# A change to a kernel

A Trainium2 kernel in Tile for eight cores. Each change is traced through the code before it is run; then its result is given, and at the end why.

## The inputs

From the reference program:

~~~python
kernel_name = 'mk_sandwich_d1_jaxref_r8_21e0ab'
~~~

The reference program's inputs, by name, type and shape, before any split over the cores:

~~~text
L0_attn_x: bfloat16 [4, 1024, 128]
L0_attn_Wq: bfloat16 [128, 128]
L0_attn_bq: bfloat16 [128]
L0_attn_Wk: bfloat16 [128, 128]
L0_attn_bk: bfloat16 [128]
L0_attn_Wv: bfloat16 [128, 128]
L0_attn_bv: bfloat16 [128]
L0_attn_Wo: bfloat16 [128, 128]
L0_attn_bo: bfloat16 [128]
L0_ffn_Wq: bfloat16 [128, 128]
L0_ffn_bq: bfloat16 [128]
L0_ffn_Wk: bfloat16 [128, 128]
L0_ffn_bk: bfloat16 [128]
L0_ffn_Wv: bfloat16 [128, 128]
L0_ffn_bv: bfloat16 [128]
L0_ffn_Wo: bfloat16 [128, 128]
L0_ffn_bo: bfloat16 [128]
L0_ffn_ln1_g: bfloat16 [128]
L0_ffn_ln1_b: bfloat16 [128]
L0_ffn_ln2_g: bfloat16 [128]
L0_ffn_ln2_b: bfloat16 [128]
L0_ffn_gate_w: bfloat16 [128, 8]
L0_ffn_gate_b: bfloat16 [8]
L0_ffn_W1: bfloat16 [8, 128, 512]
L0_ffn_b1: bfloat16 [8, 512]
L0_ffn_W2: bfloat16 [8, 512, 128]
L0_ffn_b2: bfloat16 [8, 128]
~~~

## The kernel

This version passes the check below. Parts that the changes do not touch are left out, as marked.

~~~python
import contextlib
import math
import ml_dtypes
import numpy as np
import concourse.bass as bass
from concourse import mybir
F32 = mybir.dt.float32
BF16 = mybir.dt.bfloat16
ALU = mybir.AluOpType
ACTF = mybir.ActivationFunctionType
ET = mybir.EngineType
I32 = mybir.dt.int32
GROUPS = [list(range(8))]
NB = 2
T = 1024
NQ = 256
KT = 8
H = 16
# ... lines 19 to 21 left out
NEG = -1.0e30
# ... lines 23 to 27 left out
def _tables():
# ... lines 29 to 31 left out
    for r in range(4):
# ... lines 33 to 38 left out
        for kt in range(KT):
            for j, i in enumerate(order):
                p = 128 * kt + i
                pos[r, 0, kt * 128 + j] = -(p // 64) * 64
                pos[r, 1, kt * 128 + j] = -(p % 64)
    aug = np.zeros((3, 256), np.float32)
    cb = np.zeros((128, 640), np.float32)
    cb[0:2, 512:640] = -1.0
    cb[:, 0:128] = np.eye(128)
    for g in range(2):
        for h in range(8):
            for d in range(DH):
                cb[g * 64 + h * 8 + d, 128 + g * 128 + 16 * h + d] = 1.0
# ... lines 52 to 57 left out
    s64 = 2.0 ** (-(2.0 ** -(math.log2(H) - 3)))
    slopes = np.array([s64 * s64 ** i for i in range(H)], np.float32)
# ... lines 60 to 72 left out
    return perm.astype(bf), pos.astype(bf), aug.astype(bf), cb.astype(bf), cf
def kernel(tc, ins, outs):
# ... lines 75 to 86 left out
    with contextlib.ExitStack() as es:
        cp = es.enter_context(tc.sbuf_pool(name="const", bufs=1))
        wp = es.enter_context(tc.sbuf_pool(name="work", bufs=2))
        sm = es.enter_context(tc.sbuf_pool(name="small", bufs=4))
        pp = es.enter_context(tc.sbuf_pool(name="probs", bufs=5))
        ps = es.enter_context(tc.psum_pool(name="ps", bufs=3))
# ... lines 93 to 98 stand in the diff
        ck = Clk()
        def spend(c):
            ck.ct = max(ck.ct, ck.now) + c
        class Timed:
            def __init__(self, eng, cost):
                self.eng, self.cost = eng, cost
            def __getattr__(self, name):
# ... lines 106 to 108 left out
                def call(*a, **k):
# ... lines 110 to 112 left out
                    spend(self.cost(name, ap))
# ... lines 114 to 121 left out
            return (66 + (n / 2 if n > 1024 else n)) / 960 + 0.03
        def gcost(name, ap):
            return 0.8 + 0.1 * ap.free_size() if ap.free_size() <= 16 else 0.5 + ap.free_size() * 0.002
        V_, GT = Timed(nc.vector, vcost), Timed(nc.gpsimd, gcost)
        G_, P_, A_ = nc.gpsimd, nc.tensor, nc.scalar
        def pe(c):
# ... lines 128 to 140 stand in the diff
            return t[:, 0:288].rearrange("p (q h c) -> p q h c", q=2, h=H)
        xt = [cp.tile([128, KT, 128], BF16, name=f"xt{b}") for b in range(NB)]
        def load_x(eng, b, hh):
            eng.dma_start(out=xt[b][:, 4 * hh : 4 * hh + 4, :],
                          in_=x[b, 512 * hh : 512 * hh + 512, :].rearrange("(k p) d -> p k d", p=128))
        warm = cp.tile([128, 8], F32, name="warm")
        zt = cp.tile([128, 512], BF16, name="zt")
        posr = cp.tile([128, T], BF16, name="posr")
        augK = cp.tile([128, 2, 8, 16], BF16, name="augK")
        augQ = cp.tile([128, 2, 8, 16], BF16, name="augQ")
        V_.memset(warm[:], 1.0)
        V_.memset(zt[:], 0.0)
        V_.memset(posr[:], 0.0)
        V_.memset(augK[:], 0.0)
        V_.memset(augQ[:], 0.0)
        A_.activation(out=warm[:, 0:1], in_=warm[:, 1:2], func=ACTF.Sqrt)
        hot = S("hot")
        for _ in range(11):
            P_.matmul(hot[:, 0:512], lhsT=zt[:, 0:128], rhs=zt[:], start=True, stop=True)
# ... lines 160 to 164 left out
        nc.sync.dma_start(out=posr[0:4, :], in_=pos_d[bass.ds(r_s, 1), :, :].rearrange("a p f -> (a p) f"))
        load_x(nc.sync, 0, 1)
        wr = {l + n: cp.tile([128, 128], BF16, name=l + n) for l in "af" for n in ("Wq", "Wk", "Wv", "Wo")}
        cb = cp.tile([128, 640], BF16, name="cb")
        cf = cp.tile([128, 20], F32, name="cf")
        A_.dma_start(out=wr["aWk"][:], in_=A("Wk")[:, :])
        A_.dma_start(out=wr["aWq"][:], in_=A("Wq")[:, :])
        A_.dma_start(out=cf[:], in_=cf_d[:, :])
        A_.dma_start(out=cb[:], in_=cb_d[:, :])
        G_.dma_start(out=augK[0:3, :, :, :].rearrange("p g h s -> p (g h s)"), in_=aug_d[:, :])
        G_.dma_start(out=augK[3:4, :, :, 0:8], in_=A("bk")[:].rearrange("(o g h d) -> o g h d", o=1, g=2, h=8))
        G_.dma_start(out=augQ[3:4, :, :, 0:8], in_=A("bq")[:].rearrange("(o g h d) -> o g h d", o=1, g=2, h=8))
        G_.dma_start(out=wr["aWv"][:], in_=A("Wv")[:, :])
# ... lines 178 to 186 left out
        bcs = {}
# ... lines 188 to 192 left out
        xo = [cp.tile([128, 2, 128], BF16, name=f"xo{b}") for b in range(NB)]
# ... lines 194 to 199 left out
        for n, v in [("fbo", Fi("bo")), ("l1g", Fi("ln1_g")), ("l1b", Fi("ln1_b")),
                     ("l2g", Fi("ln2_g")), ("l2b", Fi("ln2_b"))]:
# ... lines 202 to 214 left out
        ident = cb[:, 0:128]
        negm = perm[:, 128:160]
        wpad = {l + n: cp.tile([128, 2, 8, 16], BF16, name=f"{l}{n}p") for l in "af" for n in ("Wq", "Wk")}
        maskf = cp.tile([128, 8, NQ], BF16, name="maskf")
# ... lines 219 to 221 left out
        V = [[cp.tile([128, KT, H, 9], BF16, name=f"V{l}{b}") for b in range(NB)] for l in range(2)]
        Pd = {k: cp.tile([128, H, 128], BF16, name=f"Pd{k}") for k in (1, 2, 3)}
        for n in ("aWk", "aWq"):
            V_.memset(wpad[n][:], 0.0)
        G_.memset(V[0][0][:, :, :, 8:9], 1.0)
        G_.memset(mhalf[:], -0.5)
        G_.memset(ebase[:], math.e)
        def pad_w(n):
            V_.tensor_copy(wpad[n][:, :, :, 0:8], wr[n][:].rearrange("p (g h d) -> p g h d", g=2, h=8))
        def stats(src, n):
            st = sm.tile([128, 8, 6], F32, tag="st", name="st")
            mv = sm.tile([128, 8, 2], F32, tag="mv", name="mv")
            for i in range(n):
                V_.bn_stats(out=st[:, i, :], in_=src(i))
            for i in range(n):
                V_.bn_aggr(out=mv[:, i, :], in_=st[:, i, :])
            return mv
        def rstd(mv, n, act=False):
            ve = sm.tile([128, 8], F32, tag="ve", name="ve")
            V_.tensor_scalar(out=ve[:, 0:n], in0=mv[:, 0:n, 1], scalar1=EPS, scalar2=None, op0=ALU.add)
            rs = sm.tile([128, 8], F32, tag="rs", name="rs")
            if act:
                sd = sm.tile([128, 8], F32, tag="sd", name="sd")
                A_.activation(out=sd[:, 0:n], in_=ve[:, 0:n], func=ACTF.Sqrt)
                V_.reciprocal(rs[:, 0:n], sd[:, 0:n])
            else:
                GT.tensor_tensor(out=rs[:, 0:n], in0=ve[:, 0:n], in1=mhalf[:, 0:n], op=ALU.pow)
# ... lines 249 to 259 stand in the diff
            return t[:].rearrange("p g h s -> p (g h s)")
        class St:
            pass
        def new_state(l, b):
            s = St()
            s.l, s.b = l, b
            s.Kp = wp.tile([128, 2, T], BF16, tag="Kp", name="Kp")
            s.qp = wp.tile([128, 2, NQ], BF16, tag="qp", name="qp")
            s.Qm = wp.tile([128, 2, 8, NQ], BF16, tag="Qm", name="Qm")
            s.mk = sm.tile([128, 2, 2], F32, tag="mk", name="mk")
            s.mq = sm.tile([128, 2, 2], F32, tag="mq", name="mq")
            s.V = V["af".index(l)][b]
            return s
        def mm_k(s, dst, g, kT, c0, n, stop_aug=False):
            P_.matmul(dst, lhsT=flat(wpad[s.l + "Wk"])[:, 128 * g : 128 * g + 128], rhs=kT[:, c0 : c0 + n],
                      start=True, stop=s.l == "f", skip_group_check=True)
            if s.l == "a":
                P_.matmul(dst, lhsT=flat(augK)[:, 128 * g : 128 * g + 128], rhs=posr[:, c0 : c0 + n], start=False, stop=True,
                          skip_group_check=True)
        def ev_k(s, eng, src, g, c0, n):
            o = s.Kp[:, g, c0 : c0 + n]
            if s.l == "f":
                V_.tensor_scalar(out=o, in0=src, scalar1=kbf[:, g : g + 1], scalar2=None, op0=ALU.add)
            elif eng is A_:
                A_.activation(out=o, in_=src, func=ACTF.Copy)
            else:
                eng.tensor_copy(o, src)
        def mm_q(s, dst, g, qT, c0, n, first):
            P_.matmul(dst, lhsT=flat(wpad[s.l + "Wq"])[:, 128 * g : 128 * g + 128], rhs=qT, start=first, stop=s.l == "f",
                      skip_group_check=True)
            if s.l == "a":
                P_.matmul(dst, lhsT=flat(augQ)[:, 128 * g : 128 * g + 128], rhs=posr[:, 0:n], start=False, stop=True,
                          skip_group_check=True)
        def ev_q(s, src, g, c0, n):
            b = cf[:, g : g + 1] if s.l == "a" else qbf[:, g : g + 1]
            V_.tensor_scalar(out=s.qp[:, g, c0 : c0 + n], in0=src, scalar1=SCALE, scalar2=b, op0=ALU.mult, op1=ALU.add)
        def mask_q(s, g, c0, n, eng=None):
            (eng or V_).tensor_tensor(out=s.Qm[:, g, :, c0 : c0 + n], in0=s.qp[:, g, c0 : c0 + n].unsqueeze(1).to_broadcast((128, 8, n)),
                                      in1=maskf[:, :, c0 : c0 + n], op=ALU.mult)
        def mm_v(s, dst, kT, kts):
            for i, kt in enumerate(kts):
                P_.matmul(dst[:, 128 * i : 128 * i + 128], lhsT=kT[:, 128 * kt : 128 * kt + 128], rhs=wr[s.l + "Wv"][:],
                          start=(i % 4 == 0), stop=True, skip_group_check=True)
        def ev_v(s, src, kts):
            n = len(kts)
            V_.tensor_copy(s.V[:, kts[0] : kts[0] + n, :, 0:8], src[:, 0 : 128 * n].rearrange("p (k h d) -> p k h d", k=n, h=H))
        def absmax(dst, src):
            V_.tensor_reduce(out=dst, in_=src, axis=AX, op=ALU.max, apply_absolute_value=True)
        def guard(s, qts, nk, pooled, mid_work=None):
            c0, nq = 128 * qts[0], 128 * len(qts)
            mb = sm.tile([128, 2], F32, tag="mb", name="mb")
            if pooled:
                mkk = sm.tile([128, 2], F32, tag="mkk", name="mkk")
# ... lines 313 to 315 left out
            V_.tensor_tensor(out=mb[:], in0=s.mq[:, qts[0], :], in1=mkk[:] if pooled else mkk, op=ALU.mult)
            yield
            bp = M("bp")
            for g in range(2):
                P_.matmul(bp[0:1, 8 * g : 8 * g + 8], lhsT=mb[:, g : g + 1], rhs=cf[:, 11:19], start=(g == 0), stop=True,
# ... lines 321 to 324 left out
            bm = sm.tile([1, 1], F32, tag="bm", name="bm")
            V_.reduce_max(bm[:], bp[0:1, 0:16], axis=AX)
            fl = sm.tile([1, 1], I32, tag="fl", name="fl")
            V_.tensor_scalar(out=fl[:], in0=bm[:], scalar1=SAFE, scalar2=None, op0=ALU.is_gt)
            spend(0.1)
            yield
            rv = nc.values_load(fl[0:1, 0:1], engines=(ET.PE, ET.DVE), min_val=0, max_val=1)
            keep = ck.ct
            with tc.If(rv > 0, preferred_fallthrough_block=False):
                for qt in qts:
                    true_max(s, qt, nk)
                for g in range(2):
                    mask_q(s, g, c0, nq)
            ck.ct = keep
            spend(0.8)
# ... lines 340 to 346 stand in the diff
                pq = M("pq")
                po = wp.tile([128, 4, 32], BF16, tag="po", name="po")
                V_.tensor_copy(po[:], posr[:].rearrange("p (k c) -> p k c", c=128)[:, 4 * qt : 4 * qt + 4, 0:32])
                P_.matmul(pq[:, 0:1], lhsT=po[:].rearrange("p k c -> p (k c)"),
# ... lines 351 to 373 stand in the diff
            for g in range(2):
                mt = M("mt")
                P_.matmul(mt[:, 0:128], lhsT=flat(Mexp)[:, 128 * g : 128 * g + 128], rhs=ident, start=True, stop=True)
                V_.tensor_tensor(out=s.qp[:, g, qs], in0=s.qp[:, g, qs], in1=mt[:, 0:128], op=ALU.add)
        def transp_x(xn, tp):
            for i in range(4):
                P_.transpose(tp[:, 128 * i : 128 * i + 128], xn[:, i, :], perm[:, 0:128])
        def drain(gen):
            for _ in gen:
                pass
        def own(xT, hh, n):
            return xT[:].rearrange("p (k c) -> p k c", c=128)[:, 4 * hh : 4 * hh + n, 0:32]
        def act(eng_cost, **k):
            A_.activation(**k)
            ck.now += eng_cost
            ck.ct = max(ck.ct, ck.now)
# ... lines 390 to 394 left out
        xT0 = wp.tile([128, T], BF16, tag="xT", name="xT")
        xn0 = [wp.tile([128, 4, 128], BF16, tag="xn", name="xn") for _ in range(2)]
        mv0 = stats(lambda i: xt[0][:, i, :], 4)
        rs0 = rstd(mv0, 4, True)
        A_.activation(out=warm[:, 2:3], in_=warm[:, 1:2], func=ACTF.Exp)
        for i in range(4):
            norm(xn0[0][:, i, :], xt[0][:, i, :], mv0, rs0, i)
        mv1 = stats(lambda i: xt[0][:, 4 + i, :], 4)
# ... lines 403 to 409 stand in the diff
        kps = S("kps")
        for g in range(2):
            mm_k(s0, kps[:, 512 * g : 512 * g + 512], g, xT0[:], 0, 512)
        for g in range(2):
            A_.activation(out=s0.qp[:, g, 0:128], in_=qps[:, 128 * g : 128 * g + 128], func=ACTF.Identity,
                          bias=cf[:, g : g + 1], scale=SCALE)
        for g in range(2):
            ev_k(s0, A_, kps[:, 512 * g : 512 * g + 512], g, 0, 512)
        vps = S("vps")
        mm_v(s0, vps, xT0, range(0, 4))
        mask_q(s0, 1, 0, 128, G_)
        absmax(s0.mk[:, 0, 0:1], kps[:, 0:512])
        absmax(s0.mq[:, 0, :], s0.qp[:, :, 0:128])
        absmax(s0.mk[:, 0, 1:2], kps[:, 512:1024])
        drain(guard(s0, [0], 512, False, lambda: mask_q(s0, 0, 0, 128)))
        ev_v(s0, vps, range(0, 4))
        for k in (1, 2, 3):
            G_.memset(Pd[k][:, :, 0 : 32 * k], 0.0)
        G_.memset(V[0][1][:, :, :, 8:9], 1.0)
        G_.memset(Mexp[:], 0.0)
        V_.tensor_copy(maskf[:, :, 128:256], cf[:, 3:11].unsqueeze(2).to_broadcast((128, 8, 128)))
        ck.now = ck.ct = 0.0
        def prep1_second():
            s, xT = s0, xT0
            for i in range(4):
                norm(xn0[1][:, i, :], xt[0][:, 4 + i, :], mv1, rs1, i)
            yield
# ... lines 437 to 443 stand in the diff
                mm_q(s, qps[:, 128 * g : 128 * g + 128], g, own(xT, 1, 4), 128, 128, g == 0)
            pe(0.2)
            for g in (1, 0):
                ev_q(s, qps[:, 128 * g : 128 * g + 128], g, 128, 128)
            mask_q(s, 1, 128, 128, G_)
            yield
            kps = S("kps")
            for g in range(2):
                mm_k(s, kps[:, 512 * g : 512 * g + 512], g, xT[:], 512, 512)
            for g in range(2):
                act(0.48, out=s.Kp[:, g, 512:1024], in_=kps[:, 512 * g : 512 * g + 512], func=ACTF.Copy)
            mask_q(s, 0, 128, 128)
            for g in range(2):
# ... lines 457 to 491 stand in the diff
            xns = []
            for hh in range(2):
                mv = stats(lambda i: xt[b][:, 4 * hh + i, :], 4)
                rs = rstd(mv, 4)
                ck.ct -= 1.2
                xn = wp.tile([128, 4, 128], BF16, tag="xn", name="xn")
                for i in range(4):
# ... lines 499 to 514 stand in the diff
        b1c = cp.tile([128, 32], F32, name="b1c")
        cols = cp.tile([128, 8], BF16, name="cols")
        bo_bc = {}
        def consts():
            for n in ("fWk", "fWq"):
                V_.memset(wpad[n][:], 0.0)
                pad_w(n)
            for b in range(NB):
                G_.memset(V[1][b][:, :, :, 8:9], 1.0)
            tb = Mb("tb")
            P_.transpose(tb[:, 0:8], rows[:], ident[0:8, 0:8])
            P_.transpose(tb[:, 8:40], b1r[:], ident[0:32, 0:32])
            pe(0.1)
            V_.tensor_copy(cols[:, 0:4], tb[:, 0:4])
            V_.tensor_copy(b1c[:], tb[:, 8:40])
            yield
            bp = M("bpc")
            for g in range(2):
                P_.matmul(bp[:, 8 * g : 8 * g + 4], lhsT=cb[:, 128 + 128 * g : 256 + 128 * g], rhs=cols[:, 0:4],
                          start=(g == 0), stop=True, skip_group_check=True)
            pe(0.1)
            bpv = bp[:, 0:16].rearrange("p (g v) -> p g v", g=2)
            V_.tensor_scalar(out=qbf[:], in0=bpv[:, :, 1], scalar1=SCALE, scalar2=None, op0=ALU.mult)
            V_.tensor_scalar(out=kbf[:], in0=bpv[:, :, 2], scalar1=cf[:, 2:3], scalar2=None, op0=ALU.add)
            for li, l in enumerate("af"):
                bvb = cp.tile([128, 128], BF16, name="bvb" + l)
                V_.tensor_copy(bvb[:], cols[:, 3 * li : 3 * li + 1].to_broadcast((128, 128)))
                yield
                bps = M("bps")
                P_.matmul(bps[:, 0:128], lhsT=bvb[:], rhs=wr[l + "Wo"][:], start=True, stop=True)
                pe(0.1)
                t = cp.tile([128, 128], F32, name="bo_bc" + l)
                V_.tensor_tensor(out=t[:], in0=bps[:, 0:128], in1=bcs[l + "bo"][:], op=ALU.add)
                bo_bc[l] = t
                yield
        x1 = [cp.tile([128, 2, 128], F32, name=f"x1{b}") for b in range(NB)]
        y0 = [cp.tile([128, 2, 128], F32, name=f"y0{b}") for b in range(NB)]
        y0T = [cp.tile([128, NQ], BF16, name=f"y0T{b}") for b in range(NB)]
        yall = [cp.tile([128, 8, NQ], BF16, name=f"yall{b}") for b in range(NB)]
        ysel = [cp.tile([128, 4, NQ], BF16, name=f"ysel{b}") for b in range(NB)]
        accs = {}
        heads = {}
        def post_head(key):
            acc = accs[key]
            rden = sm.tile([128, 2, H], F32, tag="rden", name="rden")
            V_.reciprocal(rden[:], acc[:, :, :, 8])
            O = heads[key] = wp.tile([128, 2, H, 8], BF16, tag="O", name="O")
            V_.tensor_tensor(out=O[:], in0=acc[:, :, :, 0:8], in1=rden[:].unsqueeze(3).to_broadcast((128, 2, H, 8)), op=ALU.mult)
        def post(l, b, dst):
            O = heads[l, b]
            yield
            tp = Mb("tp")
            for q in range(2):
                P_.transpose(tp[:, 128 * q : 128 * q + 128], O[:, q, :, :].rearrange("p h d -> p (h d)"), ident)
            pe(0.15)
            OT = wp.tile([128, 256], BF16, tag="OT", name="OT")
            V_.tensor_copy(OT[:], tp[:, 0:256])
            yield
            aps = M("aps")
            for q in range(2):
                P_.matmul(aps[:, 128 * q : 128 * q + 128], lhsT=OT[:, 128 * q : 128 * q + 128], rhs=wr[l + "Wo"][:],
# ... lines 576 to 584 stand in the diff
                P_.transpose(tp[:, 128 * q : 128 * q + 128], yb[:, q, :], ident)
            pe(0.15)
            V_.tensor_copy(dst, tp[:, 0:256])
# ... lines 588 to 608 stand in the diff
        cw = [cp.tile([128, 2, NE], F32, name=f"cw{b}") for b in range(NB)]
        zacc = [cp.tile([128, 2, 128], F32, name=f"z{b}") for b in range(NB)]
# ... lines 611 to 622 stand in the diff
                P_.matmul(gp[:, 8 * q : 8 * q + 8], lhsT=hT[:, NQ * b + 128 * q : NQ * b + 128 * q + 128], rhs=gw[:],
                          start=(q == 0), stop=True, skip_group_check=True)
            pe(0.1)
            lg = sm.tile([128, 2, NE], F32, tag="lg", name="lg")
            V_.tensor_tensor(out=lg[:], in0=gp[:, 0:16].rearrange("p (q e) -> p q e", q=2),
                             in1=gb[:].unsqueeze(1).to_broadcast((128, 2, NE)), op=ALU.add)
            top = sm.tile([128, 2, 8], F32, tag="top", name="top")
            ex = sm.tile([128, 2, NE], F32, tag="ex", name="ex")
            for q in range(2):
                V_.max(top[:, q, :], lg[:, q, :])
            V_.tensor_tensor(out=ex[:], in0=lg[:], in1=top[:, :, 0:1].to_broadcast((128, 2, NE)), op=ALU.subtract)
            ee = sm.tile([128, 2, NE], F32, tag="ee", name="ee")
            GT.tensor_tensor(out=ee[:].rearrange("p q e -> p (q e)"), in0=ebase[:], in1=ex[:].rearrange("p q e -> p (q e)"),
                             op=ALU.pow)
            sel = sm.tile([128, 2, NE], F32, tag="sel", name="sel")
            V_.tensor_tensor(out=sel[:], in0=lg[:], in1=top[:, :, 1:2].to_broadcast((128, 2, NE)), op=ALU.is_ge)
            den = sm.tile([128, 2], F32, tag="den", name="den")
            V_.reduce_sum(den[:], ee[:], axis=AX)
            V_.reciprocal(den[:], den[:])
            V_.tensor_tensor(out=sel[:], in0=sel[:], in1=ee[:], op=ALU.mult)
            V_.tensor_tensor(out=cw[b][:], in0=sel[:], in1=den[:].unsqueeze(2).to_broadcast((128, 2, NE)), op=ALU.mult)
            cwb = sm.tile([128, 2, NE], BF16, tag="cwb", name="cwb")
            V_.tensor_copy(cwb[:], cw[b][:])
            yield
            ctp = Mb("ctp")
            for q in range(2):
                P_.transpose(ctp[0:8, 128 * q : 128 * q + 128], cwb[:, q, :], ident)
            pe(0.15)
            cT = sm.tile([8, 256], BF16, tag="cT", name="cT")
            V_.tensor_copy(cT[:], ctp[0:8, 0:256])
            yield
            zp = M("zp")
            for q in range(2):
                P_.matmul(zp[:, 128 * q : 128 * q + 128], lhsT=cT[:, 128 * q : 128 * q + 128], rhs=b2[:],
# ... lines 657 to 673 stand in the diff
            ov = out.rearrange("(g b) (q p r) d -> b g q p r d", b=2, q=2, r=4)
            for g in range(2):
                for q in range(2):
                    (nc.sync if (q == 0 or b == 0) else nc.scalar).dma_start(out=ov[b, g, q], in_=fall[b][:, q, 4 * g : 4 * g + 4, :])
            yield
        def pv(s, acc, Pap, kt, q, h, first):
            P_.matmul(acc[:, q, h, :], lhsT=Pap, rhs=s.V[:, kt, h, :], start=first, stop=True, skip_group_check=True)
        def get_acc(key):
            if key not in accs:
                accs[key] = accv(newacc())
                return True
            return False
        def units1(b):
            key = ("a", b)
            for q in range(2):
                for kt in range(4 * q + 4):
                    k = max(0, kt - 4 * q)
                    lo = 32 * k
                    hs = 8 if k <= 1 else 16
                    for h0 in range(0, H, hs):
                        yield unit1(key, q, kt, k, lo, hs, h0, kt >= 4 * q)
        def unit1(key, q, kt, k, lo, hs, h0, diag):
# ... lines 696 to 699 left out
            def qk():
                s = st[key]
                u.s = S()
                u.sv = u.s[:, 0 : hs * w].rearrange("p (h c) -> p h c", c=w)
                nb = 512 // w
                for i in range(hs):
                    h = h0 + i
                    g = h // 8
                    P_.matmul(u.sv[:, i, c0 : c0 + m], lhsT=s.Kp[:, g, 128 * kt : 128 * kt + 128],
                              rhs=s.Qm[:, g, h % 8, 128 * q + lo : 128 * q + 128],
                              start=(i % nb == 0), stop=True, skip_group_check=True)
                if diag:
                    for i in range(0, hs, nb):
                        n = min(nb, hs - i)
                        P_.matmul(u.sv[:, i : i + n, c0 : c0 + 32], lhsT=ident, rhs=negm.unsqueeze(1).to_broadcast((128, n, 32)),
                                  start=False, stop=True, skip_group_check=True)
            def exp():
# ... lines 717 to 722 stand in the diff
            u.qk, u.exp, u.pv = qk, exp, dopv
            u.w = (hs * m + 61) / 1200.0
            u.need = key
            return u
        def units2(b):
            for kt in range(KT):
                for h0 in range(0, H, 4):
                    yield unit2(("f", b), kt, h0)
        def unit2(key, kt, h0):
            u = St()
            def qk():
                s = st[key]
                u.s = S()
                u.sv = u.s[:].rearrange("p (h c) -> p h c", c=NQ)
                for i in range(4):
                    h = h0 + i
                    P_.matmul(u.sv[:, i, :], lhsT=s.Kp[:, h // 8, 128 * kt : 128 * kt + 128], rhs=s.Qm[:, h // 8, h % 8, :],
                              start=(i % 2 == 0), stop=True, skip_group_check=True)
            def exp():
# ... lines 742 to 747 stand in the diff
                        pv(st[key], accs[key], u.P[:, i, 128 * q : 128 * q + 128], kt, q, h0 + i, first and i == 0 and q == 0)
            u.qk, u.exp, u.pv = qk, exp, dopv
# ... lines 750 to 755 stand in the diff
            for f0 in range(0, 4, nf):
                yield unit_moe(e, t0, n, f0, nf, box, need)
        def unit_moe(e, t0, n, f0, nf, box, need):
            u = St()
            nt = n // 128
            def qk():
                u.s = S()
                u.sv = u.s[:].rearrange("p (f c) -> p f c", c=n)
                for i in range(nf):
                    f = f0 + i
                    P_.matmul(u.sv[:, i, :], lhsT=w1[:, e, 128 * f : 128 * f + 128], rhs=hT[:, t0 : t0 + n],
                              start=(i * n % 512 == 0), stop=True, skip_group_check=True)
            def exp():
                u.g1 = pp.tile([128, nf, n], BF16, tag="P", name="g1")
                for i in range(nf):
                    f = f0 + i
# ... lines 772 to 783 stand in the diff
                        V_.scalar_tensor_tensor(out=z, in0=box.yp[:, 128 * t : 128 * t + 128], scalar=cw[tt // 2][:, tt % 2, e : e + 1],
                                                in1=z, op0=ALU.mult, op1=ALU.add)
            u.qk, u.exp, u.pv = qk, exp, dopv
# ... lines 787 to 796 stand in the diff
            units.extend(us)
            return len(units) - 1
        e0 = add(units1(0))
        e1 = add(units1(1))
        e2 = add(units2(0))
        e3 = add(units2(1))
        for e in range(4):
            add(units_moe(e, 0, NQ, "early"))
        for e in range(4, 8):
            e4 = add(units_moe(e, 0, 2 * NQ, "all"))
        for e in range(4):
            e5 = add(units_moe(e, NQ, NQ, "late"))
        def qk_hold(key):
            return key
# ... lines 811 to 832 stand in the diff
                    next(side[0])
                except StopIteration:
                    side.pop(0)
        def drain_to(key):
            while key not in done and side:
                try:
                    next(side[0])
                except StopIteration:
                    side.pop(0)
                ck.now = max(ck.now, ck.ct)
        def ensure(u):
            if u.need == ("a", 0):
                if u.q1:
                    drain_to("a0b")
            else:
                drain_to(u.need)
# ... lines 849 to 852 left out
        for i in range(-LOOK, n + 1):
# ... lines 854 to 856 left out
            if 0 <= i < n:
                units[i].exp()
            if 0 <= i - 1 < n:
                units[i - 1].pv()
                side.extend(after(i - 1))
# ... lines 862 to 866 stand in the diff
~~~

## The check

Each version is built for the chip and then run in the instruction-level simulator with its race detector on. The run must end, and the outputs must be finite and agree with the reference within bounds. A version can fail by a data race, a semaphore race, a deadlock, NaN or inf, wrong values, a read of memory that it has not written, or a refusal by the build. The simulator fills memory that was never written with NaN and refuses most reads of bytes that still belong to an earlier tile. Tile gives a tile its slot at its first write; tiles of one tag take their slots in the order in which the code first writes them, while other ready work may be reordered; a deadlock over slots is found when the kernel is built.

## Change 1, to the kernel above

~~~diff
--- before.py
+++ after.py
@@ -93,6 +93,7 @@
         pa = es.enter_context(tc.psum_pool(name="pacc", bufs=1))
         pm = es.enter_context(tc.psum_pool(name="pmisc", bufs=1))
         es.enter_context(tc.manual_schedule())
+        done = {("v", "a", 0, 3)}
         class Clk:
             now = 0.0
             ct = 0.0
@@ -128,13 +129,10 @@
             spend(c + 0.3)
         def S(name="s"):
             return ps.tile([128, 1024], F32, tag="s", name=name)
-        misc = pm.tile([128, 2, 256], F32, name="misc")
-        turn = [0]
         def M(name="m"):
-            turn[0] ^= 1
-            return misc[:, turn[0], :]
+            return pm.tile([128, 512], F32, tag="m", name=name)
         def Mb(name="mb"):
-            return M().bitcast(BF16)
+            return pm.tile([128, 1024], BF16, tag="m", name=name)
         def newacc():
             return pa.tile([128, 512], F32, tag="acc", name="acc")
         def accv(t):
@@ -249,11 +247,6 @@
             return rs
         def norm(dst, src, mv, rs, i, eng=None):
             (eng or V_).tensor_scalar(out=dst, in0=src, scalar1=mv[:, i, 0:1], scalar2=rs[:, i : i + 1], op0=ALU.subtract, op1=ALU.mult)
-        def layernorm(src, dst):
-            mv = stats(lambda i: src[:, i, :], 2)
-            rs = rstd(mv, 2)
-            for q in range(2):
-                norm(dst[:, q, :], src[:, q, :], mv, rs, q)
         def bc2(t):
             return t[:].unsqueeze(1).to_broadcast((128, 2, 128))
         def flat(t):
@@ -340,7 +333,7 @@
             yield
         def true_max(s, qt, nk):
             qs = slice(128 * qt, 128 * qt + 128)
-            mx = sm.tile([128, 4, H], F32, tag="mx", name="mx")
+            mx = sm.tile([128, 2, H], F32, tag="mx", name="mx")
             neg = None
             if s.l == "a":
                 neg = wp.tile([128, T], F32, tag="neg", name="neg")
@@ -351,23 +344,23 @@
                           rhs=cb[:, 512:513], start=True, stop=True)
                 pqs = sm.tile([128, 1], F32, tag="pqs", name="pqs")
                 V_.tensor_copy(pqs[:], pq[:, 0:1])
-                for c in range(nk // 256):
+                for c in range(nk // 512):
                     pk = M("pk")
-                    P_.matmul(pk[:], lhsT=cb[:, 512:640], rhs=posr[:, 256 * c : 256 * c + 256], start=True, stop=True)
-                    V_.tensor_scalar(out=neg[:, 256 * c : 256 * c + 256], in0=pk[:], scalar1=pqs[:, 0:1], scalar2=NEG,
+                    P_.matmul(pk[:], lhsT=cb[:, 512:640], rhs=posr[:, 512 * c : 512 * c + 512], start=True, stop=True)
+                    V_.tensor_scalar(out=neg[:, 512 * c : 512 * c + 512], in0=pk[:], scalar1=pqs[:, 0:1], scalar2=NEG,
                                      op0=ALU.is_gt, op1=ALU.mult)
             for h in range(H):
-                for c in range(nk // 256):
+                for c in range(nk // 512):
                     sc = M("sc")
-                    P_.matmul(sc[:], lhsT=s.Qm[:, h // 8, h % 8, qs], rhs=s.Kp[:, h // 8, 256 * c : 256 * c + 256],
+                    P_.matmul(sc[:], lhsT=s.Qm[:, h // 8, h % 8, qs], rhs=s.Kp[:, h // 8, 512 * c : 512 * c + 512],
                               start=True, stop=True)
                     src = sc[:]
                     if s.l == "a":
-                        sb = wp.tile([128, 256], F32, tag="scs", name="scs")
-                        V_.tensor_tensor(out=sb[:], in0=sc[:], in1=neg[:, 256 * c : 256 * c + 256], op=ALU.add)
+                        sb = wp.tile([128, 512], F32, tag="scs", name="scs")
+                        V_.tensor_tensor(out=sb[:], in0=sc[:], in1=neg[:, 512 * c : 512 * c + 512], op=ALU.add)
                         src = sb[:]
                     V_.reduce_max(mx[:, c, h : h + 1], src, axis=AX)
-            for c in range(1, nk // 256):
+            for c in range(1, nk // 512):
                 V_.tensor_tensor(out=mx[:, 0, :], in0=mx[:, 0, :], in1=mx[:, c, :], op=ALU.max)
             V_.tensor_scalar(out=Mexp[:, :, :, 14], in0=mx[:, 0, :].rearrange("p (g h) -> p g h", g=2), scalar1=-1.0,
                              scalar2=None, op0=ALU.mult)
@@ -403,7 +396,7 @@
         rs1 = rstd(mv1, 4)
         tp0 = Mb("tp")
         transp_x(xn0[0], tp0)
-        A_.activation(out=xT0[:, 0:512], in_=tp0[:], func=ACTF.Copy)
+        A_.activation(out=xT0[:, 0:512], in_=tp0[:, 0:512], func=ACTF.Copy)
         qps = M("qps")
         for g in range(2):
             mm_q(s0, qps[:, 128 * g : 128 * g + 128], g, own(xT0, 0, 4), 0, 128, g == 0)
@@ -437,7 +430,7 @@
             tp = Mb("tp")
             transp_x(xn0[1], tp)
             pe(0.3)
-            V_.tensor_copy(xT[:, 512:1024], tp[:])
+            V_.tensor_copy(xT[:, 512:1024], tp[:, 0:512])
             yield
             qps = M("qps")
             for g in range(2):
@@ -457,35 +450,37 @@
                 absmax(s.mk[:, 1, g : g + 1], kps[:, 512 * g : 512 * g + 512])
             absmax(s.mq[:, 1, :], s.qp[:, :, 128:256])
             yield from guard(s, [1], 1024, True)
+            done.add("a0b")
             yield from v_side(s, xT, range(4, 8))
         def k_side(s, kT):
-            for c in range(4):
-                for g in range(2):
-                    yield
-                    kps = M("kps")
-                    mm_k(s, kps[:], g, kT[:], 256 * c, 256)
-                    pe(0.0 if c + g else 0.1)
-                    ev_k(s, V_, kps[:], g, 256 * c, 256)
-                    ck.ct -= 0.3
-            for g in range(2):
+            for g in range(2):
+                yield
+                kps = S("kps")
+                for c in range(2):
+                    mm_k(s, kps[:, 512 * c : 512 * c + 512], g, kT[:], 512 * c, 512)
+                pe(0.9 if s.l == "a" else 0.5)
+                ev_k(s, V_, kps[:], g, 0, 1024)
                 absmax(s.mk[:, 0, g : g + 1], s.Kp[:, g, :])
+                ck.ct -= 1.1
         def q_side(s, qT, eng):
+            yield
+            qps = M("qps")
+            for g in range(2):
+                mm_q(s, qps[:, NQ * g : NQ * g + NQ], g, qT, 0, NQ, g == 0)
+            pe(0.3)
             for g in (1, 0):
-                yield
-                qps = M("qps")
-                mm_q(s, qps[:], g, qT, 0, NQ, True)
-                pe(0.1)
-                ev_q(s, qps[:], g, 0, NQ)
+                ev_q(s, qps[:, NQ * g : NQ * g + NQ], g, 0, NQ)
+            for g in (1, 0):
                 mask_q(s, g, 0, NQ, eng if g == 1 else None)
             absmax(s.mq[:, 0, :], s.qp[:])
         def v_side(s, kT, kts):
-            for i in range(0, len(kts), 2):
-                yield
-                vps = M("vps")
-                mm_v(s, vps, kT, kts[i : i + 2])
-                pe(0.1)
-                ev_v(s, vps, kts[i : i + 2])
-                ck.ct -= 0.3
+            n = len(kts)
+            yield
+            vps = S("vps")
+            mm_v(s, vps, kT, kts)
+            pe(0.5)
+            ev_v(s, vps, kts)
+            done.add(("v", s.l, s.b, kts[-1]))
         def prep1(b):
             s = st["a", b] = new_state("a", b)
             xT = wp.tile([128, T], BF16, tag="xT", name="xT")
@@ -499,16 +494,16 @@
                     norm(xn[:, i, :], xt[b][:, 4 * hh + i, :], mv, rs, i, G_)
                 xns.append(xn)
             spend(1.5)
+            yield
+            tp = Mb("tp")
             for hh in range(2):
-                yield
-                tp = Mb("tp")
-                transp_x(xns[hh], tp)
-                pe(0.3)
-                V_.tensor_copy(xT[:, 512 * hh : 512 * hh + 512], tp[:])
-                spend(0.5)
+                transp_x(xns[hh], tp[:, 512 * hh : 512 * hh + 512])
+            pe(0.5)
+            V_.tensor_copy(xT[:], tp[:])
             yield from q_side(s, own(xT, 0, 8), G_)
             yield from k_side(s, xT)
             yield from guard(s, [0, 1], T, False)
+            done.add((s.l, s.b))
             yield from v_side(s, xT, range(0, 8))
         qbf = cp.tile([128, 2], F32, name="qbf")
         kbf = cp.tile([128, 2], F32, name="kbf")
@@ -576,9 +571,7 @@
                           start=(q == 0), stop=True, skip_group_check=True)
             pe(0.15)
             V_.tensor_tensor(out=dst[:], in0=aps[:, 0:256].rearrange("p (q d) -> p q d", q=2), in1=bc2(bo_bc[l]), op=ALU.add)
-        def to_T(src, dst, name):
-            yb = wp.tile([128, 2, 128], BF16, tag="yb", name=name)
-            V_.tensor_copy(yb[:], src[:])
+        def to_T(yb, dst):
             yield
             tp = Mb("tp")
             for q in range(2):
@@ -588,21 +581,34 @@
         def mid(b):
             a = wp.tile([128, 2, 128], F32, tag="a", name="a")
             yield from post("a", b, a)
-            layernorm(a, a)
-            V_.tensor_tensor(out=x1[b][:], in0=a[:], in1=xo[b][:], op=ALU.add)
-            layernorm(x1[b], y0[b])
-            yield from to_T(y0[b], y0T[b][:], "y0b")
+            mv = stats(lambda i: a[:, i, :], 2)
+            rs = rstd(mv, 2)
+            for q in range(2):
+                V_.tensor_scalar(out=a[:, q, :], in0=a[:, q, :], scalar1=mv[:, q, 0:1], scalar2=None, op0=ALU.subtract)
+            for q in range(2):
+                V_.scalar_tensor_tensor(out=x1[b][:, q, :], in0=a[:, q, :], scalar=rs[:, q : q + 1], in1=xo[b][:, q, :],
+                                        op0=ALU.mult, op1=ALU.add)
+            mv = stats(lambda i: x1[b][:, i, :], 2)
+            rs = rstd(mv, 2)
+            yb = wp.tile([128, 2, 128], BF16, tag="yb", name="yb")
+            for q in range(2):
+                norm(yb[:, q, :], x1[b][:, q, :], mv, rs, q)
+            yield from to_T(yb, y0T[b][:])
             t0 = ck.ct
             with tc.collective(replica_groups=GROUPS, shared_outs=[yall[b][:]], sems=1) as cc:
                 cc.remote_dma_broadcast_einops(yall[b][:], y0T[b][:], remote_sem=cc.sems[0], repeat="R p f -> S p R f")
                 cc.wait_inc(cc.sems[0], 16, acquire=[yall[b][:]])
             s = st["f", b] = new_state("f", b)
             yield from q_side(s, y0T[b][:], None)
+            for q in range(2):
+                norm(y0[b][:, q, :], x1[b][:, q, :], mv, rs, q)
+            G_.tensor_tensor(out=y0[b][:], in0=y0[b][:], in1=bc2(bcs["l1b"]), op=ALU.add)
             ck.ct = max(ck.ct, t0 + EXCH)
             V_.tensor_copy(ysel[b][:], yall[b][:, bass.ds(g4_v, 4), :])
             kT = ysel[b][:].rearrange("p r t -> p (r t)")
             yield from k_side(s, kT)
             yield from guard(s, [0, 1], T, False)
+            done.add((s.l, s.b))
             yield from v_side(s, kT, range(0, 8))
         h_ = [cp.tile([128, 2, 128], F32, name=f"h{b}") for b in range(NB)]
         hT = cp.tile([128, 2 * NQ], BF16, name="hT")
@@ -611,12 +617,20 @@
         def mid2(b):
             a = wp.tile([128, 2, 128], F32, tag="a", name="a2")
             yield from post("f", b, a)
-            layernorm(a, a)
-            V_.tensor_tensor(out=a[:], in0=a[:], in1=bc2(bcs["l1g"]), op=ALU.mult)
-            V_.tensor_tensor(out=a[:], in0=a[:], in1=bc2(bcs["l1b"]), op=ALU.add)
-            V_.tensor_tensor(out=h_[b][:], in0=a[:], in1=y0[b][:], op=ALU.add)
-            yield
-            yield from to_T(h_[b], hT[:, NQ * b : NQ * b + NQ], "hb")
+            mv = stats(lambda i: a[:, i, :], 2)
+            rs = rstd(mv, 2)
+            for q in range(2):
+                V_.scalar_tensor_tensor(out=a[:, q, :], in0=a[:, q, :], scalar=mv[:, q, 0:1], in1=bcs["l1g"][:],
+                                        op0=ALU.subtract, op1=ALU.mult)
+            hb = wp.tile([128, 2, 128], BF16, tag="yb", name="hb")
+            for q in range(2):
+                V_.scalar_tensor_tensor(out=hb[:, q, :], in0=a[:, q, :], scalar=rs[:, q : q + 1], in1=y0[b][:, q, :],
+                                        op0=ALU.mult, op1=ALU.add)
+            yield from to_T(hb, hT[:, NQ * b : NQ * b + NQ])
+            done.add(("h", b == 1))
+            for q in range(2):
+                V_.scalar_tensor_tensor(out=h_[b][:, q, :], in0=a[:, q, :], scalar=rs[:, q : q + 1], in1=y0[b][:, q, :],
+                                        op0=ALU.mult, op1=ALU.add)
             yield
             gp = M("gp")
             for q in range(2):
@@ -657,17 +671,27 @@
                           start=(q == 0), stop=True, skip_group_check=True)
             pe(0.15)
             V_.tensor_copy(zacc[b][:], zp[:, 0:256].rearrange("p (q d) -> p q d", q=2))
-            yield
+            G_.tensor_tensor(out=h_[b][:], in0=h_[b][:], in1=bc2(bcs["l2b"]), op=ALU.add)
+            done.add(("z", b))
         fin = [cp.tile([128, 2, 128], BF16, name=f"fin{b}") for b in range(NB)]
         fall = [cp.tile([128, 2, 8, 128], BF16, name=f"fall{b}") for b in range(NB)]
         def final(b):
             a = wp.tile([128, 2, 128], F32, tag="a", name="za")
-            layernorm(zacc[b], a)
-            V_.tensor_tensor(out=a[:], in0=a[:], in1=bc2(bcs["l2g"]), op=ALU.mult)
-            V_.tensor_tensor(out=a[:], in0=a[:], in1=bc2(bcs["l2b"]), op=ALU.add)
-            V_.tensor_tensor(out=a[:], in0=a[:], in1=h_[b][:], op=ALU.add)
-            layernorm(a, a)
-            V_.tensor_tensor(out=fin[b][:], in0=a[:], in1=x1[b][:], op=ALU.add)
+            mv = stats(lambda i: zacc[b][:, i, :], 2)
+            rs = rstd(mv, 2, b == 1)
+            for q in range(2):
+                V_.scalar_tensor_tensor(out=a[:, q, :], in0=zacc[b][:, q, :], scalar=mv[:, q, 0:1], in1=bcs["l2g"][:],
+                                        op0=ALU.subtract, op1=ALU.mult)
+            for q in range(2):
+                V_.scalar_tensor_tensor(out=a[:, q, :], in0=a[:, q, :], scalar=rs[:, q : q + 1], in1=h_[b][:, q, :],
+                                        op0=ALU.mult, op1=ALU.add)
+            mv = stats(lambda i: a[:, i, :], 2)
+            rs = rstd(mv, 2, b == 1)
+            for q in range(2):
+                V_.tensor_scalar(out=a[:, q, :], in0=a[:, q, :], scalar1=mv[:, q, 0:1], scalar2=None, op0=ALU.subtract)
+            for q in range(2):
+                V_.scalar_tensor_tensor(out=fin[b][:, q, :], in0=a[:, q, :], scalar=rs[:, q : q + 1], in1=x1[b][:, q, :],
+                                        op0=ALU.mult, op1=ALU.add)
             with tc.collective(replica_groups=GROUPS, shared_outs=[fall[b][:]], sems=1) as cc:
                 cc.remote_dma_broadcast_einops(fall[b][:], fin[b][:], remote_sem=cc.sems[0], repeat="R p q f -> S p q R f")
                 cc.wait_inc(cc.sems[0], 16, acquire=[fall[b][:]])
@@ -717,6 +741,7 @@
                 u.P = pp.tile([128, 8, 128], BF16, tag="P", name="P")[:] if k == 0 else Pd[k][:, h0 : h0 + hs, :]
                 A_.activation(out=u.P[:, :, lo:128], in_=u.sv[:, :, c0 : c0 + m], func=ACTF.Exp)
             def dopv():
+                drain_to(("v", "a", key[1], 7 if key[1] == 1 or kt >= 4 else 3))
                 first = get_acc(key)
                 for i in range(hs):
                     pv(st[key], accs[key], u.P[:, i, :], kt, q, h0 + i, first and i == 0)
@@ -742,6 +767,7 @@
                 u.P = pp.tile([128, 4, NQ], BF16, tag="P", name="P2")
                 A_.activation(out=u.P[:], in_=u.sv, func=ACTF.Exp)
             def dopv():
+                drain_to(("v", "f", key[1], 7))
                 first = get_acc(key)
                 for i in range(4):
                     for q in range(2):
@@ -750,6 +776,7 @@
             u.w = 0.905
             u.need = key
             return u
+        nyp = [0]
         def units_moe(e, t0, n, need):
             nf = 1024 // n
             box = St()
@@ -772,12 +799,15 @@
                     A_.activation(out=u.g1[:, i, :], in_=u.sv[:, i, :], func=ACTF.Gelu, bias=b1c[:, 4 * e + f : 4 * e + f + 1])
             def dopv():
                 if f0 == 0:
-                    box.yp = M("yp") if need == "late" else newacc()
+                    nyp[0] ^= ("z", 1) in done
+                    box.yp = M("yp") if nyp[0] else newacc()
                 for t in range(nt):
                     for i in range(nf):
                         P_.matmul(box.yp[:, 128 * t : 128 * t + 128], lhsT=u.g1[:, i, 128 * t : 128 * t + 128],
                                   rhs=w2[:, e, f0 + i, :], start=(t == 0 and f0 + i == 0), stop=(f0 + i == 3), skip_group_check=True)
                 if f0 + nf == 4:
+                    for b in range(t0 // NQ, (t0 + n + NQ - 1) // NQ):
+                        drain_to(("z", b))
                     for t in range(nt):
                         tt = t0 // 128 + t
                         z = zacc[tt // 2][:, tt % 2, :]
@@ -787,10 +817,6 @@
             u.w = 1.43 if nf == 4 else 1.15
             u.need = ("h", t0 + n > NQ)
             return u
-        done = set()
-        def mark(key, gen):
-            yield from gen
-            done.add(key)
         units = []
         hooks = {}
         def add(us):
@@ -811,22 +837,20 @@
         def after(i):
             if i == e0:
                 post_head(("a", 0))
-                return [mark(("f", 0), mid(0))]
+                return [mid(0)]
             if i == e1:
                 post_head(("a", 1))
-                return [mark(("f", 1), mid(1))]
+                return [mid(1)]
             if i == e2:
                 post_head(("f", 0))
-                return [mark(("h", False), mid2(0))]
+                return [mid2(0)]
             if i == e3:
                 post_head(("f", 1))
-                return [mark(("h", True), mid2(1))]
+                return [mid2(1)]
             if i == e4:
                 return [final(0)]
             return []
-        done.add("a0")
-        half_gen = mark("a0b", prep1_second())
-        side = [half_gen, mark(("a", 1), prep1(1)), consts()]
+        side = [prep1_second(), prep1(1), consts()]
         def step_side():
             while side and ck.ct <= ck.now + 0.35:
                 try:
@@ -862,5 +886,6 @@
             if 0 <= i < n:
                 ck.now += units[i].w
                 step_side()
+        A_.activation(out=warm[:, 4:5], in_=warm[:, 1:2], func=ACTF.Sqrt)
         drain_to(None)
         drain(final(1))
~~~

### Trace

1. Hunks in order.
- `done` moves to the top, seeded with `("v", "a", 0, 3)`.
- `M`/`Mb` become tiles of pool `pm` (bufs=1, tag "m"), replacing halves of one fixed bank.
- `layernorm` goes.
- `true_max` works in 512-column pieces; `mx` becomes `[128, 2, H]`, `scs` 512 wide.
- `tp0` and `tp` are sliced to 512.
- `k_side` and `v_side` use `S()` tiles, `q_side` one `M`; marks are added.
- `prep1` shares one `tp`.
- `to_T` takes `yb` ready-made; `mid`, `mid2` and `final` inline and fuse the layer norms; `l1b` goes into `y0`, `l2b` into `h_`.
- The `dopv` functions gain `drain_to`; `box.yp` alternates by `nyp`.
- `mark` goes; a Sqrt is issued before the last drain.

2. PSUM space. `ps`: 3 × 1024 × 4 B = 6 banks. `pacc`: 1. `pm`: `[128, 512]` F32 is 2048 B, and `[128, 1024]` BF16 is also 2048 B, so 1 bank. The sum is 8, which is what the Trainium skill's PSUM page gives per partition.

3. Does anything use an "m" tile after the next "m" tile has been first written? With one slot that could be a deadlock. In the prologue, `tp0` is read by the Copy into `xT0` before `qps`; `qps` is read by the two Identity activations before `bp` of the guard. In `post`, `tp` is copied to `OT` before `aps`. In `mid2` the order is `gp` → `lg`, `ctp` → `cT`, `zp` → `zacc`. In `consts`, `tb` is copied out before `bpc`, and `bpc` is read before `bps`. In `true_max`, `pq` is copied to `pqs` before `pk`, each `pk` and `sc` is consumed within its trip, and `mt` likewise. Within each generator the lifetimes do not overlap.

4. Across generators: `bp` may live over a yield (lines 321 to 324 are left out). Only `side[0]` is advanced, by `step_side` and `drain_to` alike, so no second generator runs meanwhile. `post_head` takes no "m" tile. The remaining main-loop user is `box.yp = M("yp") if nyp[0] else newacc()`.

5. `yp` lives over two units when n=512 (nf=2, f0=0 and 2). `nyp[0] ^= ("z", 1) in done` leaves 0 until `("z", 1)` is in. That is added on the last line of `mid2(1)`, the last side generator with "m" tiles; in FIFO order all others have ended. Only `final(0)` follows, and its lines allocate no PSUM. With `z1` absent, `yp` is an `acc` tile, and the `drain_to(("z", b))` before its read runs generators that touch no `acc`. `post_head(("f", 1))` is called at `after(e3)`, before the first MoE `pv`, so the attention accumulator has been read. The alternation is safe.

6. The "s" slots. `k_side` and `v_side` now take `S()` between units. Loop order is lookahead `qk`, `exp(i)`, `pv(i-1)`, side. LOOK is unseen, but likely at most two units wait for their exp when side code runs. One slot remains, its exp already issued. `kps` is filled and read by `ev_k` without a yield, `vps` by `ev_v` likewise; each returns its slot by VectorE work already written. `prep1_second` also takes `kps = S("kps")` from the same position. No cycle appears.

7. Accumulation bits in `q_side`. g=0 has start=True, clearing the bank and writing columns 0:256; for "a" the aug matmul adds there. g=1 has start=False onto columns 256:512, whose bits are clear, so it overwrites, and its aug matmul then adds. By the skill's PSUM page this is the idiom for groups on disjoint columns. In `k_side` each c has its own bank with start=True. In `mm_v` with eight kts, start falls at i=0 and 4, one per bank. In `yp` only t=0, f=0 starts, and the other columns overwrite first. Sums are correct.

8. Could TensorE write a bank that VectorE reads? Both g matmuls of `q_side` precede `ev_q`; both halves of `tp` in `prep1` precede the copy. Conflicting accesses are to one tile, which Tile orders. No conflict.

9. Keys. V for kt 0..3 of batch 0 is written in the prologue, matching the seed. `v_side(s, xT, range(4, 8))` adds `("v","a",0,7)`; a unit at kt=2 asks for 3, kt=4 for 7, and batch 1 always for 7. `("v","f",b,7)` comes from `mid`. A mark mid-generator is followed by a yield (`v_side` yields first; after `("h", b == 1)` there is a `yield`), so V and `cw` may be unwritten there; the `drain_to` in `dopv` writes them before the matmul or `z` update is emitted. MoE batch ranges: t0=0,n=256 → {0}; 0,512 → {0,1}; 256,256 → {1}. `("h", False/True)` equals `u.need`. `"a0"` was not consulted by `ensure`, and `mark`'s printed uses are all replaced.

10. Values. `x1` = (a−mean)·rs + xo, as before. `yb` is the norm of `x1`, rounded to BF16 as the former copy was. `y0` is written after `q_side` using the second `mv`, `rs`; nothing between allocates "mv" or "rs" (`q_side` makes none, and the units make none), and there are four slots. `y0` then receives `l1b` on GpSimd, SBUF only. `mid2`: (a−mean)·g·rs + (y0+l1b), equal to the old sum, and `hb` equals it in BF16. Is `h_` complete before `final`? It is written after the `h` mark, then `l2b` is added, then `("z", b)`; `final(0)` follows `e4`, whose `dopv` drained both z keys. `final(1)` follows `drain_to(None)`. Its formula matches too.

11. Legality. `scalar_tensor_tensor` has one `[128,1]` scalar and SBUF tensors from partition 0, so the quadrant hazard does not arise. `rstd(mv, 2, True)` uses Sqrt then reciprocal, as `rs0` does. `warm[:, 1:2]` was set by memset. `ev_k` over `kps[:]` spans two banks of one tensor, 1024 columns along dim 1, with matching output width. Transposes into `Mb` write even, unit-step runs at 4-byte starts.

12. `true_max`: nk is 512 or 1024, so c is 0 or 0..1, fitting `mx`. Each matmul gives 512 F32 columns, one bank. `neg` covers c pieces for all columns read. Its engines are still PE and DVE, as in `engines=`; the prior "m" tile, `bp`, is used by those two only in the printed lines. SBUF growth is `scs`, 1 KiB × 2, less 512 B of `mx`; the total cannot be formed.

13. Weighing: no fault was found. The riskiest new access is `box.yp = M("yp")`, held over two units on a one-slot tag; `nyp[0] ^= ("z", 1) in done` closes it, since no "m" user remains. Next is the early `done.add((s.l, s.b))`, closed by `drain_to(("v", ...))`. Residual doubt lies in the omitted lines and the SBUF total. The forecast is a pass.

Verdict before the run: it passes the check (chance of passing: 86 in 100).

### Result

The version passed the check.

## Why change 1 passed

A near version deadlocked:

~~~text
concourse.bass_interp.DeadlockException: Deadlock detected!
Tile ctp_3971 (needed by I-3972, InstMatmult from kernel.py::663) is waiting for a slot of tag 'm' of pool 'pmisc' (bufs=1); all of that tag's slots are held by yp_3948.
If the tiles on a line above must be live at the same time, raise bufs= for their tag or give some of them another tag.
Core 0, ins I-3973, InstMatmult from kernel.py::663 deadlocked waiting for instruction I-3972, InstMatmult from kernel.py::663 to start in instruction I-3973
Core 0, ins I-3975, InstTensorCopy from kernel.py::115 deadlocked waiting for instruction I-3973, InstMatmult from kernel.py::663 to complete in instruction I-3975
[cut]
~~~

From that version to this one:

~~~diff
--- before.py
+++ after.py
@@ -800,5 +800,5 @@
             def dopv():
                 if f0 == 0:
-                    nyp[0] ^= need != "early"
+                    nyp[0] ^= ("z", 1) in done
                     box.yp = M("yp") if nyp[0] else newacc()
                 for t in range(nt):
~~~

The riskiest spot is `box.yp`. Tag "m" of `pmisc` has one slot, and `yp` stays live from its first matmul at `f0 == 0` until `scalar_tensor_tensor` reads it when `f0 + nf == 4`; for n = 512 that is two units. Before that read, `drain_to(("z", b))` may run the rest of `mid2(1)`, which writes `gp`, `ctp` and `zp` in the same tag.

The near version toggled on `need != "early"`, so the first "all" expert took `M("yp")`. Such a unit needs only `("h", True)`, which `mid2` marks before its gate work. The message says `ctp_3971` waits for a slot of 'm' held by `yp_3948`. The code completes the cycle: the read that would free `yp` is written after the drain that writes `ctp`.

With `nyp[0] ^= ("z", 1) in done`, `nyp[0]` stays 0 and `yp` comes from `newacc()` until `("z", 1)` is marked. That mark is the last line of `mid2(1)`, after `zp` has been copied out. Side generators run first in, first out, so no "m" user remains: `final` takes no PSUM tile.

The rule, from the message and the code: under `manual_schedule`, a one-slot tile must not stay live across code that first writes another tile of its tag if the read that frees it stands behind work that waits for the new tile. The near version failed at build; nothing reached a chip.

The trace in hindsight. The forecast was right. Step 5 decided it: `nyp[0]` remains 0 until `("z", 1)`, the last act of the last side generator with "m" tiles. The near version confirms that exact line. Recounted: 6 + 1 + 1 = 8 banks; expert ranges {0}, {0, 1}, {1}; `mx` shrinks by 4 × 128 = 512 B and `scs` grows by 2 × 1 KiB. Step 6 rested on the left-out value of LOOK and on the left-out loop lines; step 4 on the left-out guard lines. The pass settles that the build finds no cycle there and that SBUF space suffices. Step 12's `true_max` branch may be not run, so its values stay unconfirmed.

To carry over. When separate fixed buffers become tiles of a one-slot tag, list what code is written between each tile's first write and last read, including generators run by a drain call. A switch to that tag is safe under a condition showing that its other users have finished.
